# A change to a kernel

A Trainium2 kernel in Tile. Each change is traced through the code before it is run; then its result is given, and at the end why.

## The inputs

The reference program's inputs, by name, type and shape:

~~~text
L0_attn_x: float32 [16, 256, 128]
L0_attn_W_qkv: float32 [128, 384]
L0_attn_ln_gamma: float32 [8]
L0_attn_ln_beta: float32 [8]
L0_attn_W_proj: float32 [128, 128]
L0_attn_b_proj: float32 [128]
L0_ffn_Wqkv: float32 [6, 128, 3072]
L0_ffn_q_scale: float32 [6, 64]
L0_ffn_k_scale: float32 [6, 64]
L0_ffn_Wo: float32 [6, 1024, 128]
L0_ffn_ln_g: float32 [6, 128]
L0_ffn_ln_b: float32 [6, 128]
L0_ffn_W1: float32 [6, 128, 682]
L0_ffn_b1: float32 [6, 682]
L0_ffn_W2: float32 [6, 341, 128]
L0_ffn_b2: float32 [6, 128]
~~~

## The kernel

This version passes the check below. Parts that the changes do not touch are left out, as marked.

~~~python
from contextlib import ExitStack
import numpy as np
import concourse.bass as bass
import concourse.tile as tile
from concourse import mybir
from concourse.masks import make_identity
from concourse._compat import with_exitstack
F32 = mybir.dt.float32
FR = mybir.dt.float32r
HP = mybir.dt.float16
BF = mybir.dt.bfloat16
AF = mybir.ActivationFunctionType
ALU = mybir.AluOpType
AX = mybir.AxisListType
PSUM = bass.MemoryType.PSUM
DEPTH = 6
LAYERS = 6
WB = 2
NV = 3
LAG_S, LAG_A, LAG_W = 1, 2, 3
OFF_S, OFF_A, OFF_W, OFF_F = 0.2, 0.4, 0.5, 0.3
ACCUM = ((), ())
NB = 16
NG = 4
GB = 4
H = 16
EPS = 1e-5
QPRE = 2.0
KPRE = 4.0
VPRE = 16.0
WOPRE = 64.0
@with_exitstack
def kernel_body(
    ctx: ExitStack,
    tc: tile.TileContext,
    x_in,
    w0,
    g0,
# ... lines 39 to 44 left out
    wo,
    lng,
    lnb,
    w1,
# ... lines 49 to 56 left out
):
    nc = tc.nc
    V, S, G, T = nc.vector, nc.scalar, nc.gpsimd, nc.tensor
    dma = nc.sync.dma_start
    const = ctx.enter_context(tc.tile_pool(name="const", bufs=1))
    dpool = ctx.enter_context(tc.tile_pool(name="dram", bufs=1, space=bass.MemoryType.DRAM))
    ident = const.tile([128, 128], F32, name="ident")
    make_identity(nc, ident)
    identb = const.tile([128, 128], BF, name="identb")
    V.tensor_copy(identb, ident)
    onesm = const.tile([128, 128], F32, name="onesm")
    G.memset(onesm, 1.0 / 128.0)
    epst = const.tile([128, 1], F32, name="epst")
    G.memset(epst, EPS)
    tab = const.tile([128, 2, 2, 2, 64], F32, name="tab")
    dma(tab, tabs)
    gkt = const.tile([128, 1], F32, name="gkt")
    dma(gkt, gk)
    xg = [const.tile([128, GB, 2, 4, 32], F32, name=f"xg{g}") for g in range(NG)]
    r1d = [dpool.tile([128, 8, 128], F32, name=f"r1d{g}") for g in range(NG)]
    st0 = ExitStack()
    init = st0.enter_context(tc.tile_pool(name="init", bufs=1))
    maskf = init.tile([128, 2, 64], F32, name="maskf")
    dma(maskf, masks)
    maskb = const.tile([128, 2, 64], BF, name="maskb")
    V.tensor_copy(maskb, maskf)
    selm = const.tile([112, 16, 128], BF, name="selm")
    V.tensor_copy(selm[0:96], ident[0:96].unsqueeze(1).to_broadcast([96, 16, 128]))
    V.tensor_copy(selm[96:112], ident[0:16, 0:16].unsqueeze(2).to_broadcast([16, 16, 128]))
    masktf = init.tile([96, 2, 128], F32, name="masktf")
    dma(masktf, maskt)
    mts = [const.tile([112, 2, 128], BF, name=f"mt{n}") for n in range(NV)]
    for n in range(NV):
        V.tensor_copy(mts[n][0:96], masktf)
    st0.close()
    wpool = ctx.enter_context(tc.tile_pool(name="wpool", bufs=1))
    S.preload_act_table_set("natural_log_exp_and_others")
    def merge(parts):
        todo = []
        for off, n, gen in parts:
            for c in range(n):
                todo.append(((c + off) / n, len(todo), gen))
        for _, _, gen in sorted(todo, key=lambda e: e[:2]):
            next(gen, None)
    def first_attention(pool, ptp, pqp, psp0, pop, pyp):
        def rsqrt(dst, src, scale):
            n = dst.shape[1]
            a = pool.tile([128, n], F32, name=f"rqa{n}")
            b = pool.tile([128, n], F32, name=f"rqb{n}")
            V.tensor_scalar(b, src, scale, EPS, ALU.mult, ALU.add)
            S.activation(a, b, AF.Ln)
            S.activation(a, a, AF.Exp, scale=-0.5)
            V.tensor_tensor(b, b, a, ALU.mult)
            V.tensor_tensor(b, b, a, ALU.mult)
            V.tensor_scalar(b, b, -0.5, 1.5, ALU.mult, ALU.add)
            V.tensor_tensor(dst, b, a, ALU.mult)
        def row_stats(xt, pre):
            mu = pool.tile([128, 4], F32, name=f"{pre}mu")
            V.tensor_reduce(mu, xt, AX.X, ALU.add)
            V.tensor_scalar(mu, mu, -1.0 / 128.0, None, ALU.mult)
            rs = pool.tile([128, 4], F32, name=f"{pre}rs")
            sq = pool.tile([128, 128], F32, name="sq0")
            for t in range(4):
                S.activation(sq, xt[:, t], AF.Square, bias=mu[:, t : t + 1], accum_out=rs[:, t : t + 1])
            rsqrt(rs, rs, 1.0 / 128.0)
            return mu, rs
        w0r = pool.tile([128, 384], F32, name="w0r", bufs=1)
        dma(w0r, w0)
        wp = pool.tile([128, 2, 128], F32, name="wp", bufs=1)
        for c in range(2):
            dma(wp[c * 64 : c * 64 + 64], wp0)
        gam = pool.tile([128, 8], F32, name="gam", bufs=1)
        bet = pool.tile([128, 8], F32, name="bet", bufs=1)
        bpt = pool.tile([128, 128], F32, name="bpt", bufs=1)
# ... lines 131 to 133 left out
        pm = pqp.tile([128, 512], F32, name="pq")
        T.matmul(pm[:, 0:384], onesm, w0r, start=True, stop=True)
        V.tensor_tensor(w0r, w0r, pm[:, 0:384], ALU.subtract)
        w3 = w0r[:, 0:256].rearrange("p (h d) -> p h d", d=8)
        wm = pool.tile([128, 32], F32, name="wm", bufs=1)
        V.tensor_reduce(wm, w3, AX.X, ALU.add)
        V.tensor_scalar(wm, wm, 0.125, None, ALU.mult)
        V.tensor_tensor(w3, w3, wm.unsqueeze(2).to_broadcast([128, 32, 8]), ALU.subtract)
        w0hl = pool.tile([128, 2, 384], FR, name="w0hl", bufs=1)
        V.tensor_copy(w0hl[:, 0], w0r)
        V.tensor_tensor(w0hl[:, 1], w0r, w0hl[:, 0].bitcast(F32), ALU.subtract)
        NV0 = 12
        v0 = [pool.tile([128, 2, 8, 18], HP, name=f"v0_{t}", bufs=1) for t in range(NV0)]
# ... lines 147 to 149 left out
        U = {}
        class Unit:
            pass
        def x_rows(t, u, s):
            return t[2 * u : 2 * u + 2].rearrange("b (j t) c -> t (b j) c", j=2)[96 - 32 * s : 128 - 32 * s]
        def stage_load(u):
            e = U[u] = Unit()
            e.xt = pool.tile([128, 4, 128], F32, name="xt", bufs=5)
            for s in range(4):
                dma(e.xt[32 * s : 32 * s + 32], x_rows(x_in, u, s))
            _, e.rs = row_stats(e.xt, "a")
            e.rv = pool.tile([128, 4], F32, name="rv")
            V.tensor_scalar(e.rv, e.rs, VPRE, None, ALU.mult)
            yield
            e.xnt = pool.tile([128, 2, 4, 128], FR, name="xnt")
            pt = ptp.tile([128, 4, 128], F32, name="pt")
            for t in range(4):
                T.transpose(pt[:, t], e.xt[:, t], ident)
            S.copy(e.xnt[:, 0], pt)
            V.tensor_tensor(e.xnt[:, 1], pt, e.xnt[:, 0].bitcast(F32), ALU.subtract)
            G.tensor_tensor(e.xt, e.xt, bpt.unsqueeze(1).to_broadcast([128, 4, 128]), ALU.add)
            yield
        def stage_qkv(u):
            e = U[u]
            e.qk = pool.tile([128, 4, 256], F32, name="qk")
            for t in range(4):
                pq = pqp.tile([128, 512], F32, name="pq")
                for n, (a, b) in enumerate(((0, 0), (0, 1), (1, 0))):
                    T.matmul(pq[:, 0:384], e.xnt[:, a, t], w0hl[:, b], start=(n == 0), stop=(n == 2))
                S.activation(e.qk[:, t], pq[:, 0:256], AF.Copy, scale=e.rs[:, t : t + 1])
# ... lines 180 to 186 left out
            sq = pool.tile([128, 128, 8], F32, name="sqk")
            S.activation(sq, qk3, AF.Square)
            sm = pool.tile([128, 128], F32, name="sm")
# ... lines 190 to 195 left out
        def stage_heads(u):
            e = U[u]
            e.hl = []
            for s in range(2):
                src = e.qk[:, :, s * 128 : s * 128 + 128].rearrange("p t (h d) -> p t h d", d=8)
                hl = pool.tile([128, 4, 16, 4, 8], HP, name=f"hl{s}")
# ... lines 202 to 209 left out
                tr = pool.tile([128, 4, 4, 128], HP, name=f"tr{s}")
# ... lines 211 to 215 left out
        def stage_soft(u, n2):
            e = U[u]
            p0 = pool.tile([128, 2, 8, 128], F32, name="p0")
            for n in range(2):
                t = 2 * n2 + n
                for jj in range(2):
                    ps = psp0.tile([128, 4, 2, 64], F32, name="ps")
# ... lines 223 to 234 left out
                    nm = pool.tile([128, 8], F32, name="nm0", bufs=4)
# ... lines 236 to 245 left out
            for n in range(2):
                pf = p0[:, n]
                S.activation(pf, pf, AF.Exp)
                ph = pool.tile([128, 2, 8, 128], HP, name="ph")
                S.copy(ph[:, 0], pf)
                G.tensor_tensor(ph[:, 1], pf, ph[:, 0], ALU.subtract)
                e.pt[n] = pool.tile([128, 16, 128], HP, name="pt0", bufs=3)
                nc.sync.dma_start_transpose(e.pt[n], ph.rearrange("p l m k -> p (l m k)"))
                yield
        def stage_out(u, n2):
            e = U[u]
            for n in range(2):
# ... lines 258 to 260 left out
                o0 = pool.tile([128, 2, 8, 8], F32, name="o0")
                for c in range(2):
                    r = slice(64 * c, 64 * c + 64)
                    po = pop.tile([128, 8, 18], F32, name="po")
# ... lines 265 to 268 left out
                    rc = pool.tile([128, 8], F32, name="rc0")
# ... lines 270 to 279 left out
                py = pyp.tile([128, 512], F32, name="py")
                T.transpose(py[:, 0:128], o0.rearrange("p c a b -> p (c a b)"), ident)
                ot0 = pool.tile([128, 128], F32, name="ot0")
                S.copy(ot0, py[:, 0:128])
                py = pyp.tile([128, 512], F32, name="py")
                for c in range(2):
                    r = slice(64 * c, 64 * c + 64)
                    for hp in range(2):
# ... lines 288 to 293 left out
                        )
                V.scalar_tensor_tensor(e.xt[:, t], py[:, 0:128], 1.0 / VPRE, e.xt[:, t], ALU.mult, ALU.add)
                yield
        def stage_norm(u):
            e = U[u]
            g, hb = divmod(u, 2)
            dma(r1d[g][:, 4 * hb : 4 * hb + 4], e.xt)
            mu, rs = row_stats(e.xt, "b")
            xn = pool.tile([128, 4, 128], F32, name="xn")
            for t in range(4):
                V.tensor_scalar(xn[:, t], e.xt[:, t], mu[:, t : t + 1], rs[:, t : t + 1], ALU.add, ALU.mult)
            yield
            pt = ptp.tile([128, 4, 128], F32, name="pt")
            for t in range(4):
                T.transpose(pt[:, t], xn[:, t], ident)
            S.copy(xg[g].rearrange("p b j s t -> p (b j) (s t)")[:, 4 * hb : 4 * hb + 4], pt)
            yield
        NU = 8
        for k in range(2 * NU + 8):
            u, half = divmod(k, 2)
            parts = []
            if half == 0:
                if u < NU:
                    parts.append((0.1, 2, stage_load(u)))
                if 0 <= u - 2 < NU:
                    parts.append((0.3, 2, stage_heads(u - 2)))
            elif 0 <= u - 1 < NU:
                parts.append((0.2, 5, stage_qkv(u - 1)))
            m, n2 = divmod(k - 6, 2)
# ... lines 323 to 330 left out
            merge(parts)
    def layernorm_half(pool, dst, src):
        pm = psm.tile([128, 512], F32, name="pm")
        T.matmul(pm, onesm, src, start=True, stop=True)
        V.tensor_tensor(dst, src, pm, ALU.subtract)
        sq = pool.tile([128, 512], F32, name="ln_sq", bufs=1)
        S.activation(sq, dst, AF.Square)
        pm = psm.tile([128, 512], F32, name="pm")
        T.matmul(pm, onesm, sq, start=True, stop=True)
        S.activation(sq, pm, AF.Ln, bias=epst)
        S.activation(sq, sq, AF.Exp, scale=-0.5)
        V.tensor_tensor(dst, dst, sq, ALU.mult)
    with ExitStack() as st:
        fa = st.enter_context(tc.tile_pool(name="fa", bufs=2))
        fps = [
            st.enter_context(tc.tile_pool(name=f"fp{n}", bufs=k, space=PSUM)) for n, k in enumerate((1, 1, 3, 2, 1))
        ]
        first_attention(fa, *fps)
    psp = ctx.enter_context(tc.tile_pool(name="psp", bufs=3, space=PSUM))
    pss = ctx.enter_context(tc.tile_pool(name="pss", bufs=1, space=PSUM))
    psa = ctx.enter_context(tc.tile_pool(name="psa", bufs=1, space=PSUM))
    pso = ctx.enter_context(tc.tile_pool(name="pso", bufs=1, space=PSUM))
    psw = ctx.enter_context(tc.tile_pool(name="psw", bufs=1, space=PSUM))
    psm = ctx.enter_context(tc.tile_pool(name="psm", bufs=1, space=PSUM))
    keep = ctx.enter_context(tc.tile_pool(name="keep", bufs=1))
    work = ctx.enter_context(tc.tile_pool(name="work", bufs=WB))
    w2t = wpool.tile([128, 3, 128], F32, name="w2t")
    G.memset(w2t, 0.0)
    b1t = wpool.tile([128, 2, 3], F32, name="b1t")
    G.memset(b1t, 0.0)
    w1hl = wpool.tile([128, 2, 2, 384], FR, name="w1hl")
    wohl = wpool.tile([128, 2, 8, 128], HP, name="wohl")
    vec = wpool.tile([128, 3], F32, name="vec")
    wq = [wpool.tile([128, 2, 512], FR, name=f"wqkv{n}") for n in range(6)]
    vbs = [keep.tile([128, H, 65], F32, name=f"vb{n}") for n in range(NV)]
    for n in range(NV):
        G.memset(vbs[n][:, :, 64:65], 1.0 / VPRE)
    kas = [keep.tile([128, H * 160 + 32], HP, name=f"kas{n}") for n in range(NV)]
    kbs = [keep.tile([128, H * 80 + 32], HP, name=f"kbs{n}") for n in range(NV)]
    for n in range(NV):
        G.memset(kas[n], 0.0)
        G.memset(kbs[n], 0.0)
    tqs = {}
    def load_qkv(i, n):
        raw = work.tile([128, 512], F32, name="wraw", bufs=2)
        dma(raw, wqkv[i][:, n * 512 : n * 512 + 512])
        V.tensor_copy(wq[n][:, 0], raw)
        G.tensor_tensor(wq[n][:, 1], raw, wq[n][:, 0].bitcast(F32), ALU.subtract)
    def load_tq(i):
        tq = work.tile([128, 2, 2, 2, 64], F32, name="tq", bufs=2)
        for s, src in ((0, qsc), (1, ksc)):
            rep = work.tile([128, 64], F32, name="srep", bufs=1)
            dma(rep, src[i].partition_broadcast(128))
            for pt in range(2):
                V.tensor_tensor(tq[:, s, pt, 0], tab[:, s, pt, 0], rep, ALU.mult)
                for hf in range(2):
                    a, b = hf * 32, 32 - hf * 32
                    V.tensor_tensor(
                        tq[:, s, pt, 1, a : a + 32], tab[:, s, pt, 1, a : a + 32], rep[:, b : b + 32], ALU.mult
                    )
        tqs[i] = tq
    def load_wo(i):
        for hb in range(2):
            rawf = work.tile([128, 4, 128], F32, name="wraw", bufs=2)
            dma(rawf, wo[i][:, hb * 4 : hb * 4 + 4])
            S.activation(wohl[:, 0, hb * 4 : hb * 4 + 4], rawf, AF.Copy, scale=WOPRE)
            V.scalar_tensor_tensor(
                wohl[:, 1, hb * 4 : hb * 4 + 4], rawf, WOPRE, wohl[:, 0, hb * 4 : hb * 4 + 4], ALU.mult, ALU.subtract
            )
    def load_w1(i):
        for t in range(2):
            raw = work.tile([128, 512], F32, name="wraw", bufs=2)
            G.memset(raw[:, 341:384], 0.0)
            dma(raw[:, 0:341], w1[i][:, t * 341 : t * 341 + 341])
            V.tensor_copy(w1hl[:, 0, t], raw[:, 0:384])
            G.tensor_tensor(w1hl[:, 1, t], raw[:, 0:384], w1hl[:, 0, t].bitcast(F32), ALU.subtract)
    def load_w2(i):
        for n, (a, k) in enumerate(((0, 128), (128, 128), (256, 85))):
            dma(w2t[0:k, n], w2[i][a : a + k])
            for t in range(2):
                dma(b1t[0:k, t, n : n + 1], b1[i][t * 341 + a : t * 341 + a + k].rearrange("(f o) -> f o", o=1))
        for n, src in enumerate((lng, lnb, b2)):
            dma(vec[:, n : n + 1], src[i].rearrange("(f o) -> f o", o=1))
    def shifted(xs, x):
        S.copy(xs[0:64], x[0:64])
        S.copy(xs[64:128, :, :, :, 1:32], x[64:128, :, :, :, 0:31])
        S.copy(xs[64:128, :, :, 0:3, 0:1], x[64:128, :, :, 1:4, 31:32])
        S.copy(xs[64:128, :, 1, 3, 0:1], x[64:128, :, 0, 0, 31:32])
        G.memset(xs[64:128, :, 0, 3, 0:1], 0.0)
    tiles = {}
    class Tl:
        pass
    def stage_x(t):
# ... lines 424 to 426 left out
        d = tiles[t] = Tl()
        d.t, d.i, d.g, d.b, d.j = t, i, g, b, j
        if j == 0:
            xs = work.tile([128, 1, 2, 4, 32], F32, name="xsa")
            shifted(xs, xg[g][:, b : b + 1])
            xhl = work.tile([128, 2, 2, 128], FR, name="xhl", bufs=3)
            xb = xs.rearrange("p b j s t -> p (b j) (s t)")
            S.copy(xhl[:, 0], xb)
            V.tensor_tensor(xhl[:, 1], xb, xhl[:, 0].bitcast(F32), ALU.subtract)
            d.xhl = xhl
        else:
            d.xhl = tiles[t - 1].xhl
    def project(d, n):
        pp = psp.tile([128, 512], F32, name="pp")
        for q, (a, c) in enumerate(((0, 0), (0, 1), (1, 0))):
            T.matmul(pp, d.xhl[:, a, d.j], wq[n][:, c], start=(q == 0), stop=(q == 2))
        if d.t % 32 == 31 and d.i + 1 < LAYERS:
            load_qkv(d.i + 1, n)
        return pp
    def stage_p(t):
        d = tiles[t]
        tq = tqs[d.i]
        d.qt = work.tile([128, H, 128], HP, name="qt", bufs=3)
        d.ka, d.kb = kas[t % NV], kbs[t % NV]
        d.kat = d.ka[:, 0 : H * 160].rearrange("p (h k) -> p h k", k=160)
        d.kbt = d.kb[:, 0 : H * 80].rearrange("p (h k) -> p h k", k=160)
        for s in (1, 0):
            r = work.tile([128, 16], F32, name="r", bufs=3)
            mcs = []
            for hb in range(2):
                pp = project(d, 2 * s + hb)
                p3 = pp.rearrange("p (h d) -> p h d", d=64)
                p4 = pp.rearrange("p (h f d) -> p h f d", f=2, d=32)
                mc = work.tile([128, 8, 64], F32, name="mc", bufs=4)
                ms = work.tile([128, 8, 2, 32], F32, name="ms", bufs=2)
                V.tensor_tensor(mc, p3, tq[:, s, d.j, 0].unsqueeze(1).to_broadcast([128, 8, 64]), ALU.mult)
                V.tensor_tensor(
                    ms,
                    p4[:, :, ::-1, :],
                    tq[:, s, d.j, 1].rearrange("p (o f d) -> p o f d", o=1, f=2).to_broadcast([128, 8, 2, 32]),
                    ALU.mult,
                )
                sq = work.tile([128, 8, 64], F32, name="sq")
                if hb in ACCUM[s]:
                    for h in range(8):
                        S.activation(sq[:, h], p3[:, h], AF.Square, accum_out=r[:, hb * 8 + h : hb * 8 + h + 1])
                else:
                    S.activation(sq, p3, AF.Square)
                    V.tensor_reduce(r[:, hb * 8 : hb * 8 + 8], sq, AX.X, ALU.add)
                G.tensor_tensor(mc, mc, ms.rearrange("p h f d -> p h (f d)"), ALU.add)
                mcs.append(mc)
                if hb == 0:
                    yield
            V.tensor_scalar(r, r, 1e-24, None, ALU.max)
            S.activation(r, r, AF.Ln)
            S.activation(r, r, AF.Exp, scale=-0.5)
            for hb in range(2):
                mc = mcs[hb]
                rb = r[:, hb * 8 : hb * 8 + 8]
                G.tensor_tensor(mc, mc, rb.unsqueeze(2).to_broadcast([128, 8, 64]), ALU.mult)
                if s == 0:
                    hl = work.tile([128, 4, 4, 64], HP, name="qhl")
                    m4 = mc.rearrange("p (m a) d -> p m a d", a=2)
                    S.copy(hl[:, :, 0:4:3], m4)
                    G.tensor_tensor(hl[:, :, 1:3], m4, hl[:, :, 0:4:3], ALU.subtract)
                    nc.sync.dma_start_transpose(d.qt[:, hb * 8 : hb * 8 + 8], hl.rearrange("p m a d -> p (m a d)"))
                else:
                    ka = work.tile([128, 8, 2, 64], HP, name="ka")
                    kb = work.tile([128, 8, 64], HP, name="kb")
                    S.copy(ka, mc.unsqueeze(2).to_broadcast([128, 8, 2, 64]))
                    G.tensor_tensor(kb, mc, ka[:, :, 0], ALU.subtract)
                    nc.sync.dma_start_transpose(
                        d.kat[:, hb * 8 : hb * 8 + 8, 0:128], ka.rearrange("p h a d -> p (h a d)")
                    )
                    nc.sync.dma_start_transpose(d.kbt[:, hb * 4 : hb * 4 + 4, 0:128], kb.rearrange("p h d -> p (h d)"))
            yield
        d.vb = vbs[t % NV]
        for hb in range(2):
            pp = project(d, 4 + hb)
            S.copy(d.vb[:, hb * 8 : hb * 8 + 8, 0:64], pp.rearrange("p (h d) -> p h d", d=64))
            if hb:
                if d.j:
                    p = tiles[t - 1]
                    V.tensor_scalar(d.kat[:, :, 128:160], p.kat[:, :, 0:32], gkt, None, ALU.mult)
                    V.tensor_scalar(d.kbt[:, :, 128:160], p.kbt[:, :, 0:32], gkt, None, ALU.mult)
            yield
    def spans(d, u):
        if u == 0:
            return 0, 96
        return 64, (96 if d.j else 64)
    def stage_s(t):
        d = tiles[t]
        nm = work.tile([128, 2, 8], F32, name="nm", bufs=3)
        for u in range(2):
            ps = pss.tile([128, 8, 64], F32, name="ps")
            kind = int(u == 1 and d.j == 0)
            T.matmul(ps, identb, maskb[:, kind : kind + 1].to_broadcast([128, 8, 64]), start=True, stop=False)
            for m in range(8):
                for a in range(2):
                    for w in range(2):
                        h, r0, c0 = 2 * m + a, 64 * a + 32 * w, 64 * u + 32 * w
                        kn = 32 if c0 == 96 and d.j == 0 else 64
                        T.matmul(
                            ps[r0 : r0 + 32, m, 0:kn],
                            d.qt[:, h, c0 : c0 + 32],
                            d.kat[:, h, c0 : c0 + kn],
                            start=False,
                            stop=(m == 7),
                        )
            V.tensor_reduce(nm[:, u], ps, AX.X, ALU.max, negate=True)
            yield
        d.va = work.tile([128, H, 65], F32, name="va", bufs=2)
        dma(d.va[0:64], d.vb[64:128])
        if d.j:
            dma(d.va[64:96], tiles[t - 1].vb[0:32])
        pm = pss.tile([16, 128], F32, name="ps")
        T.transpose(pm, nm.rearrange("p c m -> p (c m)"), ident)
        d.mt = mts[t % NV]
        S.copy(d.mt[96:112], pm.unsqueeze(1).to_broadcast([16, 2, 128]))
        yield
    def stage_a(t):
        d = tiles[t]
        ohl = work.tile([128, 2, 2, 8, 64], HP, name="ohl", bufs=2)
        pts = {}
        def scores(u, a):
            k0, rows = spans(d, u)
            if a == 0:
                pts[u] = work.tile([96, 2, 8, 64], F32, name="pt", bufs=2)
            r0 = 64 * a
            pa = psa.tile([128, 8, 64], F32, name="pa")
            for f in range(3):
                for m in range(8):
                    h = 2 * m + a
                    q = d.qt[:, h, u * 64 : u * 64 + 64]
                    if f == 0:
                        w, q = selm[:, u * 8 + m], d.mt[:, u, r0 : r0 + 64]
                    elif f == 1:
                        c0 = h * 160 + k0
                        w = d.ka[:, c0 : c0 + 128]
                    else:
                        c0 = m * 160 + k0
                        w, q = d.kb[r0 : r0 + 64, c0 : c0 + 128], q[r0 : r0 + 64]
                    T.matmul(pa[:, m], w, q, start=(f == 0 and m == 0), stop=(f == 2 and m == 7))
            S.activation(pts[u][:rows, a], pa[:rows], AF.Exp)
        def values(u, mb):
            _, rows = spans(d, u)
            vv = d.va if u else d.vb
            po = pso.tile([128, 4, 65], F32, name="po")
            for m in range(4):
                for a in range(2):
                    mm = mb * 4 + m
                    T.matmul(
                        po[64 * a : 64 * a + 64, m],
                        pts[u][:rows, a, mm],
                        vv[:rows, mm * 2 + a],
                        start=True,
                        stop=True,
                    )
            rc = work.tile([128, 4], F32, name="rc", bufs=4)
            V.reciprocal(rc, po[:, :, 64])
            of = work.tile([128, 4, 64], F32, name="of", bufs=2)
            V.tensor_tensor(of, po[:, :, 0:64], rc.unsqueeze(2).to_broadcast([128, 4, 64]), ALU.mult)
            oh = ohl[:, 0, u, mb * 4 : mb * 4 + 4]
            S.copy(oh, of)
            V.tensor_tensor(ohl[:, 1, u, mb * 4 : mb * 4 + 4], of, oh, ALU.subtract)
        for f, *p in (
            (scores, 0, 0),
            (scores, 0, 1),
# ... lines 595 to 600 left out
        ):
            f(*p)
            if (f, *p) == (values, 1, 1):
                d.ot = work.tile([128, 2, 2, 4, 128], HP, name="ot", bufs=1)
                nc.sync.dma_start_transpose(
                    d.ot.rearrange("p l c m q -> p (l c m) q"), ohl.rearrange("p l c m d -> p (l c m d)")
                )
            yield
    def stage_w(t):
        d = tiles[t]
        py = psw.tile([128, 512], F32, name="pw")
        n = 0
        for pq in range(4):
            for hp in range(2):
                for l, e in ((0, 0), (0, 1), (1, 0)):
                    T.matmul(
                        py[:, 0:128].rearrange("p (c q) -> p c q", c=2),
                        wohl[:, e, pq * 2 + hp],
                        d.ot[:, l, :, pq, hp * 64 : hp * 64 + 64],
                        start=(n == 0),
                        stop=(n == 23),
                    )
                    n += 1
        xv = xg[d.g][:, d.b, d.j].rearrange("p s t -> p (s t)")
        V.scalar_tensor_tensor(xv, py[:, 0:128], 1.0 / (VPRE * WOPRE), xv, ALU.mult, ALU.add)
        if t % 32 == 31 and d.i + 1 < LAYERS:
            load_wo(d.i + 1)
        yield
    def stage_f(i, g):
        xhl = work.tile([128, 2, 1024], FR, name="xnhl", bufs=1)
        gt = work.tile([128, 3, 1024], F32, name="gt", bufs=1)
        for k in range(2):
            cols = slice(k * 512, k * 512 + 512)
            xs = work.tile([128, 2, 2, 4, 32], F32, name="xsf")
            shifted(xs, xg[g][:, 2 * k : 2 * k + 2])
            xf = xs.rearrange("p b j s t -> p (b j s t)")
            layernorm_half(work, xf, xf)
            S.activation(xf, xf, AF.Identity, bias=vec[:, 1:2], scale=vec[:, 0:1])
            S.copy(xhl[:, 0, cols], xf)
            G.tensor_tensor(xhl[:, 1, cols], xf, xhl[:, 0, cols].bitcast(F32), ALU.subtract)
            yield
        def proj(t, n, k):
            pm = psm.tile([128, 512], F32, name="pm")
            for q, (a, c) in enumerate(((0, 0), (0, 1), (1, 0))):
                T.matmul(
                    pm,
                    w1hl[:, c, t, n * 128 : n * 128 + 128],
                    xhl[:, a, k * 512 : k * 512 + 512],
                    start=(q == 0),
                    stop=(q == 2),
                )
            return pm
        for k in range(2):
            for n in range(3):
                pm = proj(1, n, k)
                S.activation(gt[:, n, k * 512 : k * 512 + 512], pm, AF.Identity, bias=b1t[:, 1, n : n + 1])
                if n < 2 or k < 1:
                    yield
        gf = gt.rearrange("p n t -> p (n t)")
        gi = S.activation(gf, gf, AF.Gelu)
        with tc.issue_after(gi.ins), tc.high_priority():
            S.preload_act_table_set("natural_log_exp_and_others")
        yield
        for k in range(2):
            for n in range(3):
                pm = proj(0, n, k)
                gv = gt[:, n, k * 512 : k * 512 + 512]
                V.scalar_tensor_tensor(gv, pm, b1t[:, 0, n : n + 1], gv, ALU.add, ALU.mult)
                yield
        if g == NG - 1 and i + 1 < LAYERS:
            load_w1(i + 1)
        xo = xg[g].rearrange("p b j s t -> p (b j s t)")
        for k in range(2):
            pm = psm.tile([128, 512], F32, name="pm")
            for n in range(3):
                T.matmul(pm, w2t[:, n], gt[:, n, k * 512 : k * 512 + 512], start=(n == 0), stop=(n == 2))
            xv = xo[:, k * 512 : k * 512 + 512]
            V.scalar_tensor_tensor(xv, pm, vec[:, 2:3], xv, ALU.add, ALU.add)
            if k and g == NG - 1 and i + 1 < LAYERS:
                load_w2(i + 1)
            yield
    total = LAYERS * 32
    if LAYERS:
# ... lines 684 to 688 left out
        load_w2(0)
    ffn = None
    for t in range(total + LAG_W + 10 if LAYERS else 0):
        if t == 0:
            stage_x(0)
# ... lines 694 to 712 left out
    for g in range(NG):
        r1 = work.tile([128, 8, 128], F32, name="ot", bufs=1)
        dma(r1, r1d[g])
        xo = xg[g].rearrange("p b j s t -> p (b j s t)")
        yt = work.tile([128, 8, 128], F32, name="pt")
        for hb in range(2):
            pm = psm.tile([128, 4, 128], F32, name="pm")
            for t in range(4):
                c0 = (hb * 4 + t) * 128
                T.transpose(pm[:, t], xo[:, c0 : c0 + 128], ident)
            V.tensor_tensor(yt[:, hb * 4 : hb * 4 + 4], pm, r1[:, hb * 4 : hb * 4 + 4], ALU.add)
        for s in range(4):
            dma(
                out[GB * g : GB * g + GB].rearrange("b (j t) c -> t (b j) c", j=2)[96 - 32 * s : 128 - 32 * s],
                yt[32 * s : 32 * s + 32],
            )
def _constants():
    f = np.float32
    half = np.arange(0, 64, 2, dtype=f)
    inv_freq = (f(1.0) / np.power(f(10000.0), (half / f(64)).astype(f))).astype(f)
    t = np.arange(256, dtype=f)
    ang = (t[:, None] * inv_freq[None, :]).astype(f)
    cos = np.cos(ang.astype(np.float64))
    sin = np.sin(ang.astype(np.float64))
    base = ((half + f(0.4 * 64)) / f(1.4 * 64)).astype(f).astype(np.float64)
    power = ((t - 128) / 16).astype(np.float64)
    scale = base[None, :] ** power[:, None]
    e = np.rint(4 * np.log2(base))
    tabs = np.zeros((128, 2, 2, 2, 64), f)
    order = np.concatenate([np.arange(32 * w, 32 * w + 32) for w in (3, 2, 1, 0)])
    for pt in range(2):
        rows = pt * 128 + order
        fr = 2.0 ** (e if pt == 0 else -e)
        for s in range(2):
            m = scale[rows] * fr * QPRE if s == 0 else KPRE / (scale[rows] * fr)
            tabs[:, s, pt, 0] = np.concatenate([cos[rows] * m, cos[rows] * m], -1)
            tabs[:, s, pt, 1] = np.concatenate([-sin[rows] * m, sin[rows] * m], -1)
    gk = np.tile((2.0 ** (2 * e)).astype(f), 4)[:, None]
    q = np.arange(32)[:, None]
    kk = np.arange(64)[None, :]
    ok = np.where(kk < 32, kk <= q, kk - 32 >= q)
    masks = np.zeros((128, 2, 64), f)
    masks[:, 0] = np.tile(np.where(ok, 0.0, -1e30), (4, 1))
    masks[:, 1] = masks[:, 0]
    for a in range(2):
        masks[a * 64 + 32 : a * 64 + 64, 1, 32:64] = -1e30
    maskt = np.zeros((96, 2, 128), f)
    for u in range(2):
        qq = order[u * 64 : u * 64 + 64]
        kk = order[0:96] if u == 0 else np.concatenate([order[64:128], np.arange(-32, 0)])
        ok = (qq[:, None] - 32 <= kk[None, :]) & (kk[None, :] <= qq[:, None])
        maskt[:, u] = np.tile(np.where(ok, 0.0, -1e30).T, (1, 2))
    return {"tabs": tabs, "masks": masks, "maskt": maskt, "gk": gk}
_INS = [
# ... lines 767 to 783 left out
_OUTS = [((16, 256, 128), "float32")]
def kernel(**inputs):
# ... lines 786 to 789 left out
    def add(name, a):
        a = np.ascontiguousarray(a)
        arrays[name] = a
        args.append(nc.dram_tensor(name, a.shape, mybir.dt.from_np(a.dtype), kind="ExternalInput").ap())
# ... lines 794 to 802 left out
    for i, (shape, dtype) in enumerate(_OUTS):
        dt = mybir.dt.from_np(np.dtype(dtype))
        args.append(nc.dram_tensor(f"out_{i}_dram", shape, dt, kind="ExternalOutput").ap())
# ... lines 806 to 811 left out
~~~

## The check

Each version is built for the chip and then run in the instruction-level simulator with its race detector on. The run must end, and the outputs must be finite and agree with the reference within bounds. A version can fail by a data race, a semaphore race, a deadlock, NaN or inf, wrong values, a read of memory that it has not written, or a refusal by the build. The simulator fills memory that was never written with NaN and refuses most reads of bytes that still belong to an earlier tile. Tile gives a tile its slot at its first write; tiles of one tag take their slots in the order in which the code first writes them, while other ready work may be reordered; a deadlock over slots is found when the kernel is built.

## Change 1, to the kernel above

~~~diff
--- before.py
+++ after.py
@@ -25,6 +25,7 @@
 GB = 4
 H = 16
 EPS = 1e-5
+CHUNKS = ((0, 128), (128, 128), (256, 85))
 QPRE = 2.0
 KPRE = 4.0
 VPRE = 16.0
@@ -72,7 +73,9 @@
     dma(tab, tabs)
     gkt = const.tile([128, 1], F32, name="gkt")
     dma(gkt, gk)
-    xg = [const.tile([128, GB, 2, 4, 32], F32, name=f"xg{g}") for g in range(NG)]
+    xg = [const.tile([128, GB, 257], F32, name=f"xg{g}") for g in range(NG)]
+    for g in range(NG):
+        G.memset(xg[g][64:128, :, 0:1], 0.0)
     r1d = [dpool.tile([128, 8, 128], F32, name=f"r1d{g}") for g in range(NG)]
     st0 = ExitStack()
     init = st0.enter_context(tc.tile_pool(name="init", bufs=1))
@@ -150,13 +153,10 @@
         U = {}
         class Unit:
             pass
-        def x_rows(t, u, s):
-            return t[2 * u : 2 * u + 2].rearrange("b (j t) c -> t (b j) c", j=2)[96 - 32 * s : 128 - 32 * s]
         def stage_load(u):
             e = U[u] = Unit()
             e.xt = pool.tile([128, 4, 128], F32, name="xt", bufs=5)
-            for s in range(4):
-                dma(e.xt[32 * s : 32 * s + 32], x_rows(x_in, u, s))
+            dma(e.xt, x_in[2 * u : 2 * u + 2].rearrange("b (j t) c -> t (b j) c", j=2))
             _, e.rs = row_stats(e.xt, "a")
             e.rv = pool.tile([128, 4], F32, name="rv")
             V.tensor_scalar(e.rv, e.rs, VPRE, None, ALU.mult)
@@ -306,7 +306,9 @@
             pt = ptp.tile([128, 4, 128], F32, name="pt")
             for t in range(4):
                 T.transpose(pt[:, t], xn[:, t], ident)
-            S.copy(xg[g].rearrange("p b j s t -> p (b j) (s t)")[:, 4 * hb : 4 * hb + 4], pt)
+            pb = pt.rearrange("p (b j) t -> p b (j t)", j=2)
+            S.copy(xg[g][0:64, 2 * hb : 2 * hb + 2, 0:256], pb[0:64])
+            S.copy(xg[g][64:128, 2 * hb : 2 * hb + 2, 1:257], pb[64:128])
             yield
         NU = 8
         for k in range(2 * NU + 8):
@@ -331,8 +333,10 @@
             merge(parts)
     def layernorm_half(pool, dst, src):
         pm = psm.tile([128, 512], F32, name="pm")
-        T.matmul(pm, onesm, src, start=True, stop=True)
-        V.tensor_tensor(dst, src, pm, ALU.subtract)
+        T.matmul(pm.rearrange("p (b t) -> p b t", b=2), onesm, src, start=True, stop=True)
+        V.tensor_tensor(
+            dst.rearrange("p (b t) -> p b t", b=2), src, pm.rearrange("p (b t) -> p b t", b=2), ALU.subtract
+        )
         sq = pool.tile([128, 512], F32, name="ln_sq", bufs=1)
         S.activation(sq, dst, AF.Square)
         pm = psm.tile([128, 512], F32, name="pm")
@@ -360,16 +364,14 @@
     G.memset(b1t, 0.0)
     w1hl = wpool.tile([128, 2, 2, 384], FR, name="w1hl")
     wohl = wpool.tile([128, 2, 8, 128], HP, name="wohl")
-    vec = wpool.tile([128, 3], F32, name="vec")
+    b2t = wpool.tile([128, 1], F32, name="b2t")
     wq = [wpool.tile([128, 2, 512], FR, name=f"wqkv{n}") for n in range(6)]
     vbs = [keep.tile([128, H, 65], F32, name=f"vb{n}") for n in range(NV)]
     for n in range(NV):
         G.memset(vbs[n][:, :, 64:65], 1.0 / VPRE)
     kas = [keep.tile([128, H * 160 + 32], HP, name=f"kas{n}") for n in range(NV)]
-    kbs = [keep.tile([128, H * 80 + 32], HP, name=f"kbs{n}") for n in range(NV)]
     for n in range(NV):
         G.memset(kas[n], 0.0)
-        G.memset(kbs[n], 0.0)
     tqs = {}
     def load_qkv(i, n):
         raw = work.tile([128, 512], F32, name="wraw", bufs=2)
@@ -397,26 +399,31 @@
             V.scalar_tensor_tensor(
                 wohl[:, 1, hb * 4 : hb * 4 + 4], rawf, WOPRE, wohl[:, 0, hb * 4 : hb * 4 + 4], ALU.mult, ALU.subtract
             )
+    def column(dst, src):
+        dma(dst, src.rearrange("(f o) -> f o", o=1))
     def load_w1(i):
+        gb = work.tile([128, 2], F32, name="gb", bufs=1)
+        column(gb[:, 0:1], lng[i])
+        column(gb[:, 1:2], lnb[i])
         for t in range(2):
             raw = work.tile([128, 512], F32, name="wraw", bufs=2)
             G.memset(raw[:, 341:384], 0.0)
             dma(raw[:, 0:341], w1[i][:, t * 341 : t * 341 + 341])
+            for n, (a, k) in enumerate(CHUNKS):
+                column(b1t[0:k, t, n : n + 1], b1[i][t * 341 + a : t * 341 + a + k])
+            pm = psm.tile([128, 512], F32, name="pm")
+            for n in range(3):
+                T.matmul(
+                    pm[:, n : n + 1], raw[:, n * 128 : n * 128 + 128], gb[:, 1:2], start=(n == 0), stop=(n == 2)
+                )
+            V.tensor_tensor(b1t[:, t], b1t[:, t], pm[:, 0:3], ALU.add)
+            V.tensor_scalar(raw[:, 0:384], raw[:, 0:384], gb[:, 0:1], None, ALU.mult)
             V.tensor_copy(w1hl[:, 0, t], raw[:, 0:384])
             G.tensor_tensor(w1hl[:, 1, t], raw[:, 0:384], w1hl[:, 0, t].bitcast(F32), ALU.subtract)
     def load_w2(i):
-        for n, (a, k) in enumerate(((0, 128), (128, 128), (256, 85))):
+        for n, (a, k) in enumerate(CHUNKS):
             dma(w2t[0:k, n], w2[i][a : a + k])
-            for t in range(2):
-                dma(b1t[0:k, t, n : n + 1], b1[i][t * 341 + a : t * 341 + a + k].rearrange("(f o) -> f o", o=1))
-        for n, src in enumerate((lng, lnb, b2)):
-            dma(vec[:, n : n + 1], src[i].rearrange("(f o) -> f o", o=1))
-    def shifted(xs, x):
-        S.copy(xs[0:64], x[0:64])
-        S.copy(xs[64:128, :, :, :, 1:32], x[64:128, :, :, :, 0:31])
-        S.copy(xs[64:128, :, :, 0:3, 0:1], x[64:128, :, :, 1:4, 31:32])
-        S.copy(xs[64:128, :, 1, 3, 0:1], x[64:128, :, 0, 0, 31:32])
-        G.memset(xs[64:128, :, 0, 3, 0:1], 0.0)
+        column(b2t, b2[i])
     tiles = {}
     class Tl:
         pass
@@ -427,13 +434,11 @@
         d = tiles[t] = Tl()
         d.t, d.i, d.g, d.b, d.j = t, i, g, b, j
         if j == 0:
-            xs = work.tile([128, 1, 2, 4, 32], F32, name="xsa")
-            shifted(xs, xg[g][:, b : b + 1])
-            xhl = work.tile([128, 2, 2, 128], FR, name="xhl", bufs=3)
-            xb = xs.rearrange("p b j s t -> p (b j) (s t)")
+            xhl = work.tile([128, 2, 2, 4, 32], FR, name="xhl", bufs=3)
+            xb = xg[g][:, b, 0:256].rearrange("p (j w t) -> p j w t", j=2, w=4)[:, :, ::-1]
             S.copy(xhl[:, 0], xb)
             V.tensor_tensor(xhl[:, 1], xb, xhl[:, 0].bitcast(F32), ALU.subtract)
-            d.xhl = xhl
+            d.xhl = xhl.rearrange("p a j s t -> p a j (s t)")
         else:
             d.xhl = tiles[t - 1].xhl
     def project(d, n):
@@ -447,9 +452,9 @@
         d = tiles[t]
         tq = tqs[d.i]
         d.qt = work.tile([128, H, 128], HP, name="qt", bufs=3)
-        d.ka, d.kb = kas[t % NV], kbs[t % NV]
+        d.qs = work.tile([128, H, 128], HP, name="qs", bufs=2)
+        d.ka = kas[t % NV]
         d.kat = d.ka[:, 0 : H * 160].rearrange("p (h k) -> p h k", k=160)
-        d.kbt = d.kb[:, 0 : H * 80].rearrange("p (h k) -> p h k", k=160)
         for s in (1, 0):
             r = work.tile([128, 16], F32, name="r", bufs=3)
             mcs = []
@@ -484,21 +489,15 @@
                 mc = mcs[hb]
                 rb = r[:, hb * 8 : hb * 8 + 8]
                 G.tensor_tensor(mc, mc, rb.unsqueeze(2).to_broadcast([128, 8, 64]), ALU.mult)
-                if s == 0:
-                    hl = work.tile([128, 4, 4, 64], HP, name="qhl")
-                    m4 = mc.rearrange("p (m a) d -> p m a d", a=2)
-                    S.copy(hl[:, :, 0:4:3], m4)
-                    G.tensor_tensor(hl[:, :, 1:3], m4, hl[:, :, 0:4:3], ALU.subtract)
-                    nc.sync.dma_start_transpose(d.qt[:, hb * 8 : hb * 8 + 8], hl.rearrange("p m a d -> p (m a d)"))
-                else:
-                    ka = work.tile([128, 8, 2, 64], HP, name="ka")
-                    kb = work.tile([128, 8, 64], HP, name="kb")
-                    S.copy(ka, mc.unsqueeze(2).to_broadcast([128, 8, 2, 64]))
-                    G.tensor_tensor(kb, mc, ka[:, :, 0], ALU.subtract)
-                    nc.sync.dma_start_transpose(
-                        d.kat[:, hb * 8 : hb * 8 + 8, 0:128], ka.rearrange("p h a d -> p (h a d)")
-                    )
-                    nc.sync.dma_start_transpose(d.kbt[:, hb * 4 : hb * 4 + 4, 0:128], kb.rearrange("p h d -> p (h d)"))
+                hl = work.tile([128, 8, 2, 64], HP, name="hl", bufs=4)
+                S.copy(hl[:, :, 0], mc)
+                G.tensor_tensor(hl[:, :, 1], mc, hl[:, :, 0], ALU.subtract)
+                hs = slice(hb * 8, hb * 8 + 8)
+                dst = d.kat[:, hs, 0:128] if s else d.qt[:, hs]
+                nc.sync.dma_start_transpose(dst, hl.rearrange("p h a d -> p (h a d)"))
+            if s == 0:
+                for a in range(2):
+                    dma(d.qs[64 * a : 64 * a + 64], d.qt[64 - 64 * a : 128 - 64 * a])
             yield
         d.vb = vbs[t % NV]
         for hb in range(2):
@@ -508,7 +507,6 @@
                 if d.j:
                     p = tiles[t - 1]
                     V.tensor_scalar(d.kat[:, :, 128:160], p.kat[:, :, 0:32], gkt, None, ALU.mult)
-                    V.tensor_scalar(d.kbt[:, :, 128:160], p.kbt[:, :, 0:32], gkt, None, ALU.mult)
             yield
     def spans(d, u):
         if u == 0:
@@ -547,7 +545,7 @@
     def stage_a(t):
         d = tiles[t]
         ohl = work.tile([128, 2, 2, 8, 64], HP, name="ohl", bufs=2)
-        pts = {}
+        pts, ofs = {}, {}
         def scores(u, a):
             k0, rows = spans(d, u)
             if a == 0:
@@ -557,15 +555,12 @@
             for f in range(3):
                 for m in range(8):
                     h = 2 * m + a
-                    q = d.qt[:, h, u * 64 : u * 64 + 64]
                     if f == 0:
                         w, q = selm[:, u * 8 + m], d.mt[:, u, r0 : r0 + 64]
-                    elif f == 1:
+                    else:
                         c0 = h * 160 + k0
                         w = d.ka[:, c0 : c0 + 128]
-                    else:
-                        c0 = m * 160 + k0
-                        w, q = d.kb[r0 : r0 + 64, c0 : c0 + 128], q[r0 : r0 + 64]
+                        q = (d.qt if f == 1 else d.qs)[:, h, u * 64 : u * 64 + 64]
                     T.matmul(pa[:, m], w, q, start=(f == 0 and m == 0), stop=(f == 2 and m == 7))
             S.activation(pts[u][:rows, a], pa[:rows], AF.Exp)
         def values(u, mb):
@@ -584,11 +579,13 @@
                     )
             rc = work.tile([128, 4], F32, name="rc", bufs=4)
             V.reciprocal(rc, po[:, :, 64])
-            of = work.tile([128, 4, 64], F32, name="of", bufs=2)
+            if mb == 0:
+                ofs[u] = work.tile([128, 8, 64], F32, name="of", bufs=2)
+            of = ofs[u][:, mb * 4 : mb * 4 + 4]
             V.tensor_tensor(of, po[:, :, 0:64], rc.unsqueeze(2).to_broadcast([128, 4, 64]), ALU.mult)
-            oh = ohl[:, 0, u, mb * 4 : mb * 4 + 4]
-            S.copy(oh, of)
-            V.tensor_tensor(ohl[:, 1, u, mb * 4 : mb * 4 + 4], of, oh, ALU.subtract)
+            if mb == 1:
+                S.copy(ohl[:, 0, u], ofs[u])
+                V.tensor_tensor(ohl[:, 1, u], ofs[u], ohl[:, 0, u], ALU.subtract)
         for f, *p in (
             (scores, 0, 0),
             (scores, 0, 1),
@@ -621,8 +618,12 @@
                         stop=(n == 23),
                     )
                     n += 1
-        xv = xg[d.g][:, d.b, d.j].rearrange("p s t -> p (s t)")
-        V.scalar_tensor_tensor(xv, py[:, 0:128], 1.0 / (VPRE * WOPRE), xv, ALU.mult, ALU.add)
+        yv = py[:, 0:128].rearrange("p (s t) -> p s t", t=32)
+        for a in range(2):
+            r = slice(64 * a, 64 * a + 64)
+            c0 = 128 * d.j + a
+            xv = xg[d.g][r, d.b, c0 : c0 + 128].rearrange("p (w t) -> p w t", t=32)[:, ::-1]
+            V.scalar_tensor_tensor(xv, yv[r], 1.0 / (VPRE * WOPRE), xv, ALU.mult, ALU.add)
         if t % 32 == 31 and d.i + 1 < LAYERS:
             load_wo(d.i + 1)
         yield
@@ -631,11 +632,8 @@
         gt = work.tile([128, 3, 1024], F32, name="gt", bufs=1)
         for k in range(2):
             cols = slice(k * 512, k * 512 + 512)
-            xs = work.tile([128, 2, 2, 4, 32], F32, name="xsf")
-            shifted(xs, xg[g][:, 2 * k : 2 * k + 2])
-            xf = xs.rearrange("p b j s t -> p (b j s t)")
-            layernorm_half(work, xf, xf)
-            S.activation(xf, xf, AF.Identity, bias=vec[:, 1:2], scale=vec[:, 0:1])
+            xf = work.tile([128, 512], F32, name="xsf")
+            layernorm_half(work, xf, xg[g][:, 2 * k : 2 * k + 2, 0:256])
             S.copy(xhl[:, 0, cols], xf)
             G.tensor_tensor(xhl[:, 1, cols], xf, xhl[:, 0, cols].bitcast(F32), ALU.subtract)
             yield
@@ -653,11 +651,11 @@
         for k in range(2):
             for n in range(3):
                 pm = proj(1, n, k)
-                S.activation(gt[:, n, k * 512 : k * 512 + 512], pm, AF.Identity, bias=b1t[:, 1, n : n + 1])
+                S.copy(gt[:, n, k * 512 : k * 512 + 512], pm)
                 if n < 2 or k < 1:
                     yield
-        gf = gt.rearrange("p n t -> p (n t)")
-        gi = S.activation(gf, gf, AF.Gelu)
+        for n in range(3):
+            gi = S.activation(gt[:, n], gt[:, n], AF.Gelu, bias=b1t[:, 1, n : n + 1])
         with tc.issue_after(gi.ins), tc.high_priority():
             S.preload_act_table_set("natural_log_exp_and_others")
         yield
@@ -669,13 +667,15 @@
                 yield
         if g == NG - 1 and i + 1 < LAYERS:
             load_w1(i + 1)
-        xo = xg[g].rearrange("p b j s t -> p (b j s t)")
         for k in range(2):
             pm = psm.tile([128, 512], F32, name="pm")
             for n in range(3):
                 T.matmul(pm, w2t[:, n], gt[:, n, k * 512 : k * 512 + 512], start=(n == 0), stop=(n == 2))
-            xv = xo[:, k * 512 : k * 512 + 512]
-            V.scalar_tensor_tensor(xv, pm, vec[:, 2:3], xv, ALU.add, ALU.add)
+            yv = pm.rearrange("p (b t) -> p b t", b=2)
+            for a in range(2):
+                r = slice(64 * a, 64 * a + 64)
+                xv = xg[g][r, 2 * k : 2 * k + 2, a : a + 256]
+                V.scalar_tensor_tensor(xv, yv[r], b2t[r], xv, ALU.add, ALU.add)
             if k and g == NG - 1 and i + 1 < LAYERS:
                 load_w2(i + 1)
             yield
@@ -713,19 +713,15 @@
     for g in range(NG):
         r1 = work.tile([128, 8, 128], F32, name="ot", bufs=1)
         dma(r1, r1d[g])
-        xo = xg[g].rearrange("p b j s t -> p (b j s t)")
         yt = work.tile([128, 8, 128], F32, name="pt")
-        for hb in range(2):
-            pm = psm.tile([128, 4, 128], F32, name="pm")
-            for t in range(4):
-                c0 = (hb * 4 + t) * 128
-                T.transpose(pm[:, t], xo[:, c0 : c0 + 128], ident)
-            V.tensor_tensor(yt[:, hb * 4 : hb * 4 + 4], pm, r1[:, hb * 4 : hb * 4 + 4], ALU.add)
-        for s in range(4):
-            dma(
-                out[GB * g : GB * g + GB].rearrange("b (j t) c -> t (b j) c", j=2)[96 - 32 * s : 128 - 32 * s],
-                yt[32 * s : 32 * s + 32],
-            )
+        for a in range(2):
+            r = slice(64 * a, 64 * a + 64)
+            pm = psp.tile([128, 8, 64], F32, name="pp")
+            for t in range(8):
+                c0 = t % 2 * 128 + a
+                T.transpose(pm[:, t], xg[g][r, t // 2, c0 : c0 + 128], ident[r, r])
+            V.tensor_tensor(yt[:, :, r], pm, r1[:, :, r], ALU.add)
+        dma(out[GB * g : GB * g + GB].rearrange("b (j t) c -> t (b j) c", j=2), yt)
 def _constants():
     f = np.float32
     half = np.arange(0, 64, 2, dtype=f)
~~~

### Trace

1. Hunks in order.
- `CHUNKS`: constant.
- `xg` becomes `[128, GB, 257]` F32; memset of column 0 on partitions 64:128.
- `stage_load`: `x_rows` goes; one DMA fills `e.xt` in natural token order.
- `stage_norm`: two copies from PSUM `pt` into `xg`, columns 0:256 and 1:257.
- `layernorm_half`: 3-D `src`, `pm` viewed `[128, 2, 256]`.
- `vec` replaced by `b2t`; `kbs` removed.
- `load_w1`: `gb`, `b1t` loads, three one-column matmuls into tag `pm`, `raw` scaled. `load_w2` loads `b2t`; `shifted` removed.
- `stage_x`: `xhl` read straight from `xg`, windows reversed.
- `stage_p`: tags `qs` (bufs 2), `hl` (bufs 4); half-swap DMAs; `kbt` scaling removed.
- `scores`: f = 2 uses `d.ka` against `d.qs`.
- `values`: `of` becomes `[128, 8, 64]`.
- `stage_w`, `stage_f`: residual written per partition half; bias moved into three Gelus.
- Tail: half-partition transposes into tag `pp`; one output DMA per group.

2. Layout of `xg`. Partitions 0:64 hold token t in column t; partitions 64:128 hold it in column t+1, column 0 zero. A read of `0:256` gives token t below and token t−1 above, which is what `shifted` built, including the step from j=0 to j=1 (column 128 holds token 127). `stage_norm` for u = 0, 1, 7 gives (g, hb) = (0,0), (0,1), (3,1), batches `2*hb : 2*hb+2`; all four batches are written. Is column 256 on partitions 0:64, never written, read? `stage_w` with a=0, j=1 reads 128:256; `stage_f` a=0 reads 0:256; the tail a=0, t odd reads 128:256. Only a=1 reaches column 256, on partitions 64:128. Column 0 above is never rewritten, since a=1 starts at column 1.

3. Token order. The first attention now runs in natural order and `r1d` follows it; its score and value lines are left out. In `stage_x`, `[:, :, ::-1]` on w puts window 3−s at slot s, matching `order = (3, 2, 1, 0)` in `tabs` and `maskt`. `stage_w` reverses the same way: `yv` slot s lands in columns `c0 + 32*(3−s)`. `stage_f` and the tail use natural order on both sides, and `yt` `[t, (b j), c]` matches the output view. Does `stage_w` of tile (b, 0), writing column 128 above, reach tile (b, 1)? Both tiles take `xhl` from the copy at `j == 0`, traced earlier.

4. Folding of the norm. W1ᵀ(γ·x + β) + b1 = (γ·W1)ᵀx + (W1ᵀβ + b1). The matmuls read `raw` before `tensor_scalar` scales it, so β meets the unscaled weights. n=0 has `start=True`, clearing the bank's bits; n=1 and n=2 write columns 1 and 2 with bits clear and overwrite, as the Trainium skill, "PSUM — Partial Sum Buffer", describes. All three write 128 partitions. For n=2, `raw[:, 341:384]` is zero, so partitions 85:128 add 0 to the memset zeros of `b1t` in every layer. Rows 0:k are reloaded before each add, so nothing accumulates across layers.

5. `b1t` timing. `load_w1(i + 1)` is called after the Gelus and after the six `proj(0, n, k)` reads of group 3; no layer-i read of `b1t` follows. `b2t` is last read at k=1 just before `load_w2(i + 1)`. The prologue call of `load_w1(0)` is not printed; `w1hl` needs it. Tag `pm` has one slot; each `load_w1` tile is released by its VectorE add, which needs, among others, DMAs and `wraw` and `gb` slots. Gelu with bias computes gelu(x + b), equal to the old two steps.

6. Split precision. `hl` per head is [hi 64 | lo 64]; the transpose gives `qt[:, h]` = [q_hi; q_lo] and `kat[:, h]` = [k_hi; k_lo]. f=1 gives hi·hi + lo·lo. `qs` with a=0 takes `qt[64:128]` into 0:64, a=1 the reverse, so f=2 gives k_hi·q_lo + k_lo·q_hi. The sum is the full product. `stage_s` now sees hi·hi + lo·lo for the maximum, a small shift that cancels in the normalisation. `gkt` tiles 32 values four times, fitting both halves. Last weight window: h=15, k0=64 ends at 2400+64+128 = 2592 = `H*160+32`, inside the memset tile.

7. Slots of `qs`, bufs 2. It is first written in the fourth of six chunks of `stage_p(t)` and last read by `scores(1, 1)` in `stage_a(t)`, `LAG_A = 2` trips later. So `qs(2)` needs the slot of `qs(0)` in the trip that runs `stage_a(0)`; likewise 66 with 64, 191 with 189. Can the wait close a cycle? Release needs the score matmuls of t−2, which need `qt`, `ka`, `mt` of t−2, the single `pa` bank and `pts`. The SP queue also carries `d.va` of t−1 and `d.ot` of t−2; `scores` for t−2 needs neither, and `values(1, ·)` of t−2 reads a `va` traced one trip earlier. The swap DMAs block nothing that those matmuls need through a shared tag. The driver loop and the order of scores and values are left out.

8. `of`: two tiles per token tile, two slots, each released by its own copy and subtract at mb = 1. Even if u=0 and u=1 were interleaved, both would fit. `hl`: four per `stage_p`, four slots.

9. Space, bytes per partition. Added: `qs` 8192, `hl` 8192, `of` +2048, `xg` +64, `gb` small. Removed: `kbs` 7872, `qhl` 4096, `ka` 4096, `kb` 2048, `xsa` 2048. Net about −1.6 KiB. In the first-attention phase only `xg` grows, 4112 against 4096 each. PSUM: `[128, 8, 64]` F32 is 2048 bytes, one bank, the size of `pp`.

10. Operand legality. Two-SBUF-input VectorE instructions: in `stage_f`, `b2t[r]` and `xv` both start at 64·a, meeting the same-start check in the Trainium skill, "VectorE: DVE Perf Modes"; each has one PSUM input. The tail add has `pm` in PSUM and `r1` from partition 0. Odd column offsets are F32, element-aligned. Tail transposes: data and `ident[r, r]` start on the same partition, row tile 0 or 64. Different row tiles of one tiling mode must not write one bank and quadrant unordered; `pm` is allocated inside the `a` loop, so a=0 and a=1 get separate tiles, and three slots rotate with a release between reuses. The eight transposes of one tile write disjoint 64-column ranges without accumulating. The mean matmul streams 512 elements into one bank, output and input both `[128, 2, 256]`.

11. Weighing. No certain fault was found: reads of `xg` stay on written columns, the algebra of steps 4 and 6 holds, and space shrinks. The riskiest new access is the 257-wide `xg`, closed by the memset of column 0 and the offset `a` used only on partitions 64:128. The residual risks, in order: a slot cycle on `qs` at build, a refusal of the one-column matmul or half-partition transposes, then a token-order dependence in the unprinted first attention. The forecast is a pass.

Verdict before the run: it passes the check (chance of passing: 66 in 100).

### Result

The version passed the check.

## Why change 1 passed

A near version failed with a data race:

~~~text
PsumBankConflict: PSUM bank conflict (core 0): PE WRITE(pm_76905) and the earlier PE WRITE(pm_76905) both use PSUM bank 7, partitions 0-31, and nothing orders them: the earlier instruction is PE instruction #87808 and engine PE is only synchronized with PE instructions through #87807. PSUM collision: two Tensor Engine matmuls from different row tiles (stationary operands at SBUF partitions 0 and 64, tiling mode 64x128) write the same PSUM bank quadrant (partitions 0-127 and 0-127) without ordering. The PE array runs different row tiles of one tiling mode concurrently; on trn2 this is NRT error 1004 (PSUM_COLLISION) at 4 or more fp32 columns per matmul and silently wrong sums at 1-2 columns.
[cut]
~~~

From that version to this one:

~~~diff
--- before.py
+++ after.py
@@ -715,13 +715,11 @@
         dma(r1, r1d[g])
         yt = work.tile([128, 8, 128], F32, name="pt")
-        for hb in range(2):
-            pm = psm.tile([128, 4, 128], F32, name="pm")
-            for t in range(4):
-                b, j = 2 * hb + t // 2, t % 2
-                for a in range(2):
-                    r = slice(64 * a, 64 * a + 64)
-                    c0 = 128 * j + a
-                    T.transpose(pm[:, t, r], xg[g][r, b, c0 : c0 + 128], ident[r, r])
-            V.tensor_tensor(yt[:, hb * 4 : hb * 4 + 4], pm, r1[:, hb * 4 : hb * 4 + 4], ALU.add)
+        for a in range(2):
+            r = slice(64 * a, 64 * a + 64)
+            pm = psp.tile([128, 8, 64], F32, name="pp")
+            for t in range(8):
+                c0 = t % 2 * 128 + a
+                T.transpose(pm[:, t], xg[g][r, t // 2, c0 : c0 + 128], ident[r, r])
+            V.tensor_tensor(yt[:, :, r], pm, r1[:, :, r], ALU.add)
         dma(out[GB * g : GB * g + GB].rearrange("b (j t) c -> t (b j) c", j=2), yt)
 def _constants():
~~~

The new 257-column `xg` keeps partitions 64:128 one column ahead, so the tail must transpose each half separately: `xg[g][r, t // 2, c0 : c0 + 128]` against `ident[r, r]`, starting at partition 0 or 64. These are different row tiles.

The near version wrote both halves into one tile, `pm[:, t, r]` of `psm.tile([128, 4, 128], ...)`, 2048 bytes, one bank, with `a` innermost. The message reports two PE writes to `pm_76905`, bank 7, with operands at partitions 0 and 64: likely the a=0 and a=1 transposes of one `t`. Disjoint columns did not help.

The deciding rule is stated in the message and in the Trainium skill, "PSUM — Partial Sum Buffer": different row tiles of one tiling mode may not write one bank quadrant at once, and software must order them. The two agree.

The passing version puts `pm = psp.tile([128, 8, 64], F32, name="pp")` inside `for a in range(2)`. Each half gets its own 2048-byte tile; all eight transposes of a tile share one row tile. A slot is reused only after the `V.tensor_tensor` that reads it. Behaviour on the chip: not run.

The trace in hindsight. Step 10 decided it: it named the row-tile rule and closed it with `pm` allocated inside the `a` loop, the line the near version lacked. Step 11 named the `xg` columns and the `qs` slots as risks and did not list this bank risk. The result settles its three doubts: no slot cycle on `qs`, no refusal of the one-column matmul or half-partition transposes, no token-order dependence in the first attention. Steps 3, 5 and 7 rested on left-out lines: the first attention's score and value code, the `load_w1(0)` call and the driver loop.

To carry over. When a change splits matmuls or transposes by partition half (operands starting at 0 and 64) and both halves write the same PSUM partitions, check that each half writes its own PSUM tile, or that a wait or an explicit drain orders them; disjoint columns of one bank do not protect them.
